# A change to a kernel

A Trainium2 kernel in raw Bass. Each change is traced through the code before it is run; then its result is given, and at the end why.

## The inputs

From the reference program:

~~~python
kernel_name = 'mk_cond_seq_d2_seqx_r4_13ce27'
~~~

The reference program's inputs, by name, type and shape:

~~~text
x: float32 [16, 256, 256]
cond_1024: float32 [16, 256]
mask_BxSxSx11_ik0: int32 [16, 256, 256, 11]
L0_cond_W_self: float32 [256, 512]
L0_cond_b_self: float32 [256]
L0_cond_w_bias: float32 [11]
L0_cond_b_bias: float32 []
L0_cond_Wq: float32 [2, 256, 256]
L0_cond_bq: float32 [2, 256]
L0_cond_Wk: float32 [2, 256, 256]
L0_cond_bk: float32 [2, 256]
L0_cond_Wout: float32 [2, 16, 16, 256]
L0_cond_bout: float32 [2, 256]
L1_cond_mat_qkv_w: float32 [768, 256]
L1_cond_q_bias: float32 [256]
L1_cond_v_bias: float32 [256]
L1_cond_scale_mul: float32 [1, 16, 1, 1]
L1_cond_proj_w: float32 [256, 256]
L1_cond_proj_b: float32 [256]
L1_cond_ada_w: float32 [1536, 256]
L1_cond_ada_b: float32 [1536]
L1_cond_fc1_w: float32 [1024, 256]
L1_cond_fc1_b: float32 [1024]
L1_cond_fc2_w: float32 [256, 1024]
L1_cond_fc2_b: float32 [256]
~~~

## The kernel

This version passes the check below. Parts that the changes do not touch are left out, as marked.

~~~python
from contextlib import ExitStack
import concourse.bass as bass
from concourse import mybir
from concourse.alu_op_type import AluOpType as ALU
F32 = mybir.dt.float32
BF16 = mybir.dt.bfloat16
I32 = mybir.dt.int32
ACT = mybir.ActivationFunctionType
AX_X = mybir.AxisListType.X
P = 128
B, N, F = 16, 256, 256
T = N // P
C2 = F // P
H, HD = 16, 16
HT = P // HD
M, L = 20, 11
G4 = 4 * M
# ... lines 18 to 23 left out
SLOT = 16
NSLOT = 6
KROWS = NSLOT * SLOT
Q_PARTS = (0, 0, 0, 1, 1, 2)
K_PARTS = (0, 1, 2, 0, 1, 0)
def ge(eng, sem, value):
    if not isinstance(value, int) or value > 0:
        eng.wait_ge(sem, value)
# ... lines 32 to 43 left out
def following(f):
    return None if f is None or (isinstance(f, int) and f == B - 1) else f + 1
def build(nc, t):
    with ExitStack() as top:
        def alloc(scope, name, shape, dt=F32):
            return scope.enter_context(nc.sbuf_tensor(name, shape, dt))
        def sems(scope, *names):
            return [scope.enter_context(nc.semaphore(n)) for n in names]
# ... lines 52 to 59 left out
        head_of_row = alloc(top, "head_of_row", [P, HT])
# ... lines 61 to 71 left out
        late_weights, = sems(top, "late_weights")
        LATE = 9 * 16
        with ExitStack() as graph:
# ... lines 75 to 83 left out
            k_all = alloc(graph, "k_all", [P, 2 * C2, B * M])
            v_all = alloc(graph, "v_all", [P, 2 * C2, B * M])
            with ExitStack() as setup:
# ... lines 87 to 96 left out
                x20 = alloc(setup, "x20", [P, C2, B * M])
                nz20 = alloc(setup, "nz20", [P, B * M])
                cond20 = alloc(setup, "cond20", [P, C2, B * M])
                feat20 = alloc(setup, "feat20", [P, C2, B * M])
                scale_in = alloc(setup, "scale_in", [P, H])
                (consts_set, first_in, ada_in, kv_in, small_in, exp_made, sig_made, silu_made, cond_mm,
                 cond_out, sum20_mm, nz_made, cond20_made, feat20_mm, feat20_made, kv_mm, kv_out,
                 ada_mm, ada_out, chain) = sems(
# ... lines 105 to 109 left out
                def _(sp):
# ... lines 111 to 113 left out
                    for k in range(C2):
                        sp.dma_start(x20[:, k, :].rearrange("p (b m) -> p b m", m=M),
                                     t["xT"][k * P:(k + 1) * P, :].rearrange("p (b n) -> p b n", b=B)[:, :, 0:M]
# ... lines 117 to 124 left out
                def _(pool):
# ... lines 126 to 134 left out
                    nc.gpsimd.affine_select(out=head_of_row[:], in_=head_of_row[:], compare_op=ALU.is_ge, fill=0.0,
                                            base=0, pattern=[[-HD, HT]], channel_multiplier=1).then_inc(chain, 1)
                    pool.wait_ge(chain, 3)
                    nc.gpsimd.affine_select(out=head_of_row[:], in_=head_of_row[:], compare_op=ALU.is_ge, fill=0.0,
                                            base=HD - 1, pattern=[[HD, HT]], channel_multiplier=-1).then_inc(consts_set, 1)
# ... lines 140 to 142 left out
                def _(act):
# ... lines 144 to 161 left out
                    for c in range(2 * C2):
                        act.wait_ge(kv_mm, 2 * c + 1)
                        nc.scalar.activation(k_all[:, c, :], ps[:, 4, 0:B * M], ACT.Identity,
                                             bias=b_k[:, c // C2, c % C2:c % C2 + 1]).then_inc(kv_out, 1)
                        act.wait_ge(kv_mm, 2 * c + 2)
                        nc.scalar.activation(v_all[:, c, :], ps[:, 5, 0:B * M], ACT.Copy).then_inc(kv_out, 1)
                @block.vector
                def _(dve):
# ... lines 170 to 173 left out
                    nc.vector.tensor_scalar(b_q[:], b_q[:], float(HD) ** -0.5, None, ALU.mult).then_inc(chain, 1)
# ... lines 175 to 180 left out
                    nc.vector.tensor_tensor(silu[:], condT[:], sig[:], ALU.mult).then_inc(silu_made, 1)
# ... lines 182 to 184 left out
                    nc.vector.tensor_scalar(nz20[:], ps[:, 1, 0:B * M], 0.0, None, ALU.not_equal).then_inc(nz_made, 1)
                    dve.wait_ge(nz_made, 1)
                    dve.wait_ge(cond_out, 1)
                    for k in range(C2):
                        nc.vector.tensor_tensor(cond20[:, k, :].rearrange("p (b m) -> p b m", m=M),
                                                nz20[:].rearrange("p (b m) -> p b m", m=M),
                                                q_cond[:, k, :].unsqueeze(2).broadcast_to([P, B, M]), ALU.mult).then_inc(cond20_made, 1)
                    dve.wait_ge(cond20_made, C2)
                    dve.wait_ge(feat20_mm, 1)
                    for k in range(C2):
                        nc.vector.scalar_tensor_tensor(out=feat20[:, k, :], in0=ps[:, 2 + k, 0:B * M], scalar=b_self[:, k:k + 1],
# ... lines 196 to 202 left out
                def _(pe):
# ... lines 204 to 210 left out
                    for k in range(C2):
                        mm = nc.tensor.matmul(ps[:, 1, 0:B * M], ones[:], x20[:, k, :], start=(k == 0), stop=(k == C2 - 1))
                    mm.then_inc(sum20_mm, 1)
                    for f in range(C2):
                        for k in range(C2):
                            mm = nc.tensor.matmul(ps[:, 2 + f, 0:B * M], w_x[:, k, f * P:(f + 1) * P], x20[:, k, :],
# ... lines 217 to 227 left out
                    for c in range(2 * C2):
                        d, f = c // C2, c % C2
                        for bank, w in ((4, w_k), (5, w_o)):
                            ge(pe, kv_out, 2 * c + bank - 5)
                            for k in range(C2):
                                mm = nc.tensor.matmul(ps[:, bank, 0:B * M], w[:, d, k, f * P:(f + 1) * P], feat20[:, k, :],
                                                      start=(k == 0), stop=(k == C2 - 1))
                            mm.then_inc(kv_mm, 1)
            graph_block(nc, graph, t, alloc, sems, ps, dict(
                x_res=x_res, ident=ident, ones=ones, head_of_row=head_of_row, w_x=w_x, w_q=w_q, b_self=b_self, b_q=b_q,
                b_out_sum=b_out_sum, w_label=w_label, b_label=b_label, q_cond=q_cond, k_all=k_all, v_all=v_all))
        with ExitStack() as attention:
            attention_block(nc, attention, t, alloc, sems, ps, dict(
                x_res=x_res, ident=ident, ident_b=ident_b, neg_half=neg_half, ln_eps=ln_eps, zero=zero, w_qkv=w_qkv, w_proj=w_proj, ada=ada,
                bias_qk=bias_qk, b_v=b_v, b_proj=b_proj, head_scale=head_scale, late_weights=late_weights, LATE=LATE))
        with ExitStack() as ffn:
            ffn_block(nc, ffn, t, alloc, sems, ps, dict(
# ... lines 245 to 247 left out
def graph_block(nc, scope, t, alloc, sems, ps, g):
    x_res, ident, ones, head_of_row = g["x_res"], g["ident"], g["ones"], g["head_of_row"]
    w_x, w_q, b_self, b_q, b_out_sum = g["w_x"], g["w_q"], g["b_self"], g["b_q"], g["b_out_sum"]
    w_label, b_label, q_cond, k_all, v_all = g["w_label"], g["b_label"], g["q_cond"], g["k_all"], g["v_all"]
    E2 = T * 2 * M
# ... lines 253 to 255 left out
    weighted = alloc(scope, "weighted", [P, E2 * L])
    count = alloc(scope, "count", [P, E2])
    no_edge = alloc(scope, "no_edge", [P, E2])
    label_bias = alloc(scope, "label_bias", [P, E2])
    edge_bias = alloc(scope, "edge_bias", [P, 2, T, 2, M])
    nz = alloc(scope, "nz", [P, N])
    cond = alloc(scope, "cond", [P, C2, N])
    qT = alloc(scope, "qT", [P, 2, 2, C2, N])
    k_blocks = alloc(scope, "k_blocks", [P, 2, 2 * C2, HT, M])
    v_masked = alloc(scope, "v_masked", [P, 2 * C2, HT, M])
    v_blocks = alloc(scope, "v_blocks", [G4, 2, H // 2, 64])
    scores = alloc(scope, "scores", [P, 2, 2, T, H, M])
    row_max = alloc(scope, "row_max", [P, 2, T, H])
    total = alloc(scope, "row_sum", [P, 2, T, H])
    inverse = alloc(scope, "row_inverse", [P, 2, T, H])
    weightT = alloc(scope, "weightT", [G4, 2, T, 4, P])
    outT = alloc(scope, "outT", [P, C2, N])
    xT_in, x_arrived, adj_in = (sems(scope, f"{n}_even", f"{n}_odd") for n in ("xT_in", "x_in_arrived", "adj_in"))
    (sums_mm, nz_made, cond_made, feat_mm, feat_out, q_mm, q_out, kb_made, vm_made, vt_mm,
     vb_made, cnt_made, lab_w, lab_made, neg_made, edge_made, aff_mm, aff_out, max_made, shifted, exp_made,
     sum_made, rec_made, norm_made, wT_mm, wT_out, pv_mm, outT_made, out_mm, x_made) = sems(
        scope, "sums_mm", "nz_made_g", "cond_made", "feat_mm", "feat_out", "q_mm", "q_out",
        "kb_made", "vm_made", "vt_mm", "vb_made", "cnt_made", "lab_w", "lab_made", "neg_made", "edge_made",
        "aff_mm", "aff_out", "max_made", "shifted", "exp_made_g", "sum_made", "rec_made", "norm_made", "wT_mm", "wT_out",
        "pv_mm", "outT_made", "out_mm", "x_made")
    block = scope.enter_context(nc.Block())
    def feat_at(b):
        return x_res[:, bass.ds(b * T, T), :]
    @block.sync
    def _(sp):
        def turn(f, b, c, par):
            if f is not None:
                ge(sp, feat_mm, f - 1)
                sp.dma_start(xT[:, par], t["xT"][:, bass.ds(f * N, N)].rearrange("(k p) n -> p k n", p=P)).then_inc(xT_in[par], 16)
                ge(sp, lab_w, f - 1)
                ge(sp, cnt_made, f - 1)
                sp.dma_start(adj[:, par].rearrange("p (t e) -> p t e", t=T),
                             t["adj"][bass.ds(f * N, N), :].rearrange("(t p) e -> p t e", p=P)).then_inc(adj_in[par], 16)
            if b is not None:
                ge(sp, x_made, b - 1)
                sp.dma_start(x_in[:, 1 - par], t["x"][bass.ds(b * N, N), :].rearrange("(t p) f -> p t f", p=P)
                             ).then_inc(x_arrived[1 - par], 16)
        turns(turn, sp, 3)
    @block.gpsimd
    def _(pool):
        own = head_of_row[:].unsqueeze(2).broadcast_to([P, HT, M])
        def shift(b, par, d):
            pool.wait_ge(max_made, 2 * b + d + 1)
            nc.gpsimd.tensor_tensor(scores[:, par, d], scores[:, par, d], row_max[:, d].unsqueeze(3).broadcast_to([P, T, H, M]),
                                    ALU.subtract).then_inc(shifted, 1)
        def normalise(b, par, d):
            pool.wait_ge(rec_made, 2 * b + d + 1)
            nc.gpsimd.tensor_tensor(scores[:, par, d], scores[:, par, d], inverse[:, d].unsqueeze(3).broadcast_to([P, T, H, M]),
# ... lines 309 to 318 stand in the diff
                for k in range(2 * C2):
                    nc.gpsimd.tensor_tensor(k_blocks[:, par, k], k_all[:, k, bass.ds(f * M, M)].unsqueeze(1).broadcast_to([P, HT, M]),
# ... lines 321 to 326 stand in the diff
    @block.scalar
    def _(act):
        def exponentials(b, par, d):
            act.wait_ge(shifted, 2 * b + d + 1)
            nc.scalar.activation(scores[:, par, d], scores[:, par, d], ACT.Exp).then_inc(exp_made, 1)
        def take_queries(f, par, d):
            act.wait_ge(q_mm, 2 * f + d + 1)
            for k in range(C2):
                nc.scalar.activation(qT[:, par, d, k, :], halves(ps, 2 + d)[:, k, :], ACT.Identity,
                                     bias=b_q[:, d, k:k + 1], scale=float(HD) ** -0.5).then_inc(q_out, 1)
        def take_weights(c, d):
            act.wait_ge(wT_mm, 2 * c + d + 1)
            ge(act, pv_mm, c)
            nc.scalar.activation(weightT[:, d], ps[0:G4, 6:8, :].rearrange("p t (c n) -> p t c n", c=4),
                                 ACT.Copy).then_inc(wT_out, 1)
        def turn(f, b, c, par):
            if f is not None:
                act.wait_ge(nz_made, f + 1)
                ge(act, feat_out, f)
                for k in range(C2):
                    nc.scalar.activation(cond[:, k, :], nz[:], ACT.Identity, bias=b_self[:, k:k + 1],
                                         scale=q_cond[:, k, bass.ds(f, 1)]).then_inc(cond_made, 1)
            if c is not None:
                take_weights(c, 0)
                take_weights(c, 1)
            if f is not None:
                take_queries(f, par, 0)
            if b is not None:
                exponentials(b, 1 - par, 0)
                act.wait_ge(vt_mm, 2 * b + 2)
                ge(act, pv_mm, b - 1)
                nc.scalar.activation(v_blocks[:, 1 - par], ps[0:G4, 0, :].rearrange("p (c v) -> p c v", v=64),
                                     ACT.Copy).then_inc(vb_made, 1)
                exponentials(b, 1 - par, 1)
            if f is not None:
                ge(act, aff_mm, 2 * (f - 1))
                take_queries(f, par, 1)
        turns(turn, act, 3)
    @block.vector
    def _(dve):
        def raw_scores(b, par, d):
            dve.wait_ge(edge_made, b + 1)
            dve.wait_ge(aff_mm, 2 * b + d + 1)
            ge(dve, wT_mm, 2 * (b - 2) + d + 1)
            for tt in range(T):
                nc.vector.tensor_tensor(
                    scores[:, par, d, tt], ps[:, 4 + tt, 0:H * M].rearrange("p (h m) -> p h m", m=M),
                    edge_bias[:, par, tt, d, :].unsqueeze(1).broadcast_to([P, H, M]), ALU.add).then_inc(aff_out, 1)
            dve.wait_ge(aff_out, T * (2 * b + d + 1))
            nc.vector.tensor_reduce(row_max[:, d], scores[:, par, d], AX_X, ALU.max).then_inc(max_made, 1)
        def nonzero(f):
            dve.wait_ge(sums_mm, f + 1)
            ge(dve, cond_made, C2 * f)
# ... lines 380 to 384 left out
        def label_products(f, par):
# ... lines 386 to 388 left out
            nc.vector.tensor_tensor(weighted[:].rearrange("p (e l) -> p e l", l=L), edges,
                                    w_label[:].unsqueeze(1).broadcast_to([P, E2, L]), ALU.mult).then_inc(lab_w, 1)
        def label_sums(f, par):
            dve.wait_ge(cnt_made, f + 1)
            nc.vector.tensor_scalar(no_edge[:], count[:], 0.0, NEG, ALU.is_le, ALU.mult).then_inc(neg_made, 1)
# ... lines 394 to 412 left out
        def residual(c, par):
# ... lines 414 to 416 left out
            nc.vector.scalar_tensor_tensor(
                out=x_res[:, bass.ds(c * T, T), :].rearrange("p t f -> p (t f)"), in0=ps[:, 0, :], scalar=0.0,
# ... lines 419 to 443 left out
    def _(pe):
        def raw_scores(b, par, d):
# ... lines 446 to 448 left out
            if d == 0:
                pe.wait_ge(nz_made, B if following(b) is None else b + 2)
                pe.wait_ge(vm_made, 2 * C2 * (b + 1))
                ge(pe, x_made, b - 1)
            else:
                pe.wait_ge(vt_mm, 2 * b + 1)
            for tt in range(T):
                for k in range(C2):
                    mm = nc.tensor.matmul(ps[:, 4 + tt, k * HT * M:(k + 1) * HT * M], qT[:, par, d, k, tt * P:(tt + 1) * P],
# ... lines 458 to 480 left out
        def values_transposed(b, j):
            for k in range(2 * C2):
                o = (2 * k + j) * 64
                mm = nc.tensor.transpose(ps[0:G4, 0, o:o + 64],
                                         v_masked[64 * j:64 * j + 64, k, 4 * j:4 * j + 4].rearrange("p h m -> p (h m)"),
                                         ident[64 * j:64 * j + 64, 64 * j:64 * j + 64])
            mm.then_inc(vt_mm, 1)
# ... lines 488 to 528 left out
                values_transposed(b, 1)
            if c is not None:
                output_channels(c, par, B if f is None else f + 1)
            if f is not None:
                queries(f, 1)
            if c is not None:
                output_tokens(c, B if b is None else b + 1)
        turns(turn, pe, 3)
def norm_stats(nc, x_res, b, stats, stats_made):
    for tt in range(T):
        nc.vector.bn_stats(stats[:, tt, :], x_res[:, bass.ds(b * T + tt, 1), :].rearrange("p a f -> p (a f)")).then_inc(stats_made, 1)
def norm_moments(nc, stats, mean_var, mv_made):
    for tt in range(T):
        nc.vector.bn_aggr(mean_var[:, tt, :], stats[:, tt, :]).then_inc(mv_made, 1)
def norm_root(pool, nc, b, mean_var, g, var_eps, rstd, mv_made, eps_made, rstd_made):
    pool.wait_ge(mv_made, T * (b + 1))
    nc.gpsimd.tensor_tensor(var_eps[:], mean_var[:, :, 1], g["ln_eps"][:], ALU.add).then_inc(eps_made, 1)
    pool.wait_ge(eps_made, b + 1)
    nc.gpsimd.tensor_tensor(rstd[:], var_eps[:], g["neg_half"][:], ALU.pow).then_inc(rstd_made, 1)
def attention_block(nc, scope, t, alloc, sems, ps, g):
    x_res, ident, ident_b = g["x_res"], g["ident"], g["ident_b"]
    w_qkv, w_proj, ada, bias_qk = g["w_qkv"], g["w_proj"], g["ada"], g["bias_qk"]
    b_v, b_proj, head_scale = g["b_v"], g["b_proj"], g["head_scale"]
    HH = T * 2 * H
    parts_dram = nc.dram_tensor("parts_dram", (2, HT, 3, HD, C2 * N), BF16, kind="Internal").ap()
    stats = alloc(scope, "stats", [P, T, 6])
    mean_var = alloc(scope, "mean_var", [P, T, 2])
    var_eps = alloc(scope, "var_eps", [P, T])
    rstd = alloc(scope, "rstd", [P, T])
    x_hat = alloc(scope, "x_hat", [P, T, F])
    x1T = alloc(scope, "x1T", [P, 2, C2, N])
    qk = alloc(scope, "qk", [P, T, 2 * F])
    squares = alloc(scope, "squares", [P, T, 2 * F])
    sum_sq = alloc(scope, "sum_sq", [P, HH])
    minus_half = alloc(scope, "minus_half", [P, HH])
    root = [alloc(scope, f"root{i}", [P, HH]) for i in range(2)]
    root_sq = alloc(scope, "root_sq", [P, HH])
    root_err = alloc(scope, "root_err", [P, HH])
    qkn = alloc(scope, "qkn", [P, T, 2 * F])
    parts = alloc(scope, "parts", [P, 2, 3, C2 * N], BF16)
    rest = alloc(scope, "rest", [P, 2, C2 * N])
    q_stack = alloc(scope, "q_stack", [KROWS + 1, 2, H, N], BF16)
    k_stack = alloc(scope, "k_stack", [KROWS + 1, 2, H, N], BF16)
    v_ones = alloc(scope, "v_ones", [P, 2, T, H, 2 * HD])
    neg_max = alloc(scope, "neg_max", [P, T, H], BF16)
    neg_maxT = alloc(scope, "neg_maxT", [HT, 2, N], BF16)
    probsT = alloc(scope, "probsT", [P, 4, 1024])
    o_sumsT = alloc(scope, "o_sumsT", [P, 2, 2 * N])
    denom = alloc(scope, "denom", [P, T, H])
    o_tok = alloc(scope, "o_tok", [P, T, F])
    oT = alloc(scope, "oT", [P, C2, N])
    projT = alloc(scope, "projT", [P, C2, N])
    b_gated = alloc(scope, "b_gated", [P, C2, B])
# ... lines 582 to 593 stand in the diff
    ROW_GROUPS = 16
    FIRST = (0, 0, 0, 0, 0, 2, 3, 6, 8, 11, 14)
    def groups(b, s):
        return () if b is None else range(FIRST[s], FIRST[s + 1])
    def late_groups(c, s):
        return range(FIRST[SLOTS] + s, FIRST[SLOTS] + s + 1) if c is not None and FIRST[SLOTS] + s < ROW_GROUPS else ()
    def group_bank(n):
        return 3 + (n if n < 10 else n + 1) % 3
    def maxima_bank(i):
        return 3 + (10, 17)[i] % 3
    @block.sync
    def _(sp):
        def max_row(b, par, i):
            sp.wait_ge(m_out, 2 * b + i + 1)
            sp.dma_start(q_stack[KROWS:KROWS + 1, par, HT * i:HT * (i + 1)], neg_maxT[:, i, :]).then_inc(m_row_in[i], 16)
        def turn(f, b, c, d, par):
            if c is not None:
                max_row(c, par, 1)
            if f is not None:
                ge(sp, stack_in, f * (9 * 16))
                for part, made in enumerate((high_made, mid_made, low_made)):
                    for w in range(2):
                        sp.wait_ge(made, 2 * f + w + 1)
                        sp.dma_start(parts_dram[w, :, part], parts[:, w, part]).then_inc(parts_out, 16)
            if b is not None:
                max_row(b, 1 - par, 0)
            if f is not None:
                sp.wait_ge(parts_out, 6 * 16 * (f + 1))
                ge(sp, st_mm, f * 8 - 8)
                def rows(stack, at, n):
                    return stack[at * SLOT:(at + n) * SLOT, par].rearrange("p (h c) n -> p h (c n)", c=C2)
                def whole(w, part, n):
                    return parts_dram[w, :, part:part + n].rearrange("h a d x -> (a d) h x")
                for slot, part in enumerate(Q_PARTS):
                    sp.dma_start(rows(q_stack, slot, 1), whole(0, part, 1)).then_inc(stack_in, 16)
                for slot, n in ((0, 3), (3, 2), (5, 1)):
                    sp.dma_start(rows(k_stack, slot, n), whole(1, 0, n)).then_inc(stack_in, 16)
# ... lines 631 to 640 stand in the diff
            if ahead is not None:
                norm_root(pool, nc, ahead, mean_var, g, var_eps, rstd, mv_made, eps_made, rstd_made)
            if f is not None:
                for w in range(2):
                    pool.wait_ge(mid_made, 2 * f + w + 1)
                    nc.gpsimd.tensor_tensor(parts[:, w, 2, :], rest[:, w, :], parts[:, w, 1, :], ALU.subtract).then_inc(low_made, 1)
        turns(turn, pool, 4)
    @block.scalar
    def _(act):
        def shift_scale(n, par):
            act.wait_ge(xt_mm, n + 1)
            ge(act, v_mm, n - 1)
            for k in range(C2):
                nc.scalar.activation(x1T[:, par, k, :], halves(ps, 1)[:, k, :], ACT.Identity,
                                     bias=ada[:, 4 * C2 + k, bass.ds(n, 1)],
                                     scale=ada[:, 2 * C2 + k, bass.ds(n, 1)]).then_inc(x1_out, 1)
        def square(f, tt):
            act.wait_ge(qk_out, T * f + tt + 1)
            ge(act, ss_made, T * f)
            nc.scalar.activation(squares[:, tt, :], qk[:, tt, :], ACT.Square).then_inc(sq_made, 1)
        def take_v(b, par):
# ... lines 662 to 668 stand in the diff
            act.wait_ge(m_mm, 2 * b + i + 1)
            ge(act, m_row_in[i], 16 * b)
            nc.scalar.activation(neg_maxT[:, i, :], ps[0:HT, maxima_bank(i), 0:N // 2].bitcast(BF16), ACT.Copy).then_inc(m_out, 1)
        def probabilities(c, s):
            act.wait_ge(st_mm, 8 * c + s + 1)
            ge(act, pv_mm, 4 * c + s // 2 - 1)
            nc.scalar.activation(probsT[:, s % 4, :], ps[:, 6:8, :].rearrange("p a n -> p (a n)"),
                                 ACT.Exp).then_inc(exp_made, 1)
        def take_sums(c, i):
            act.wait_ge(pv_mm, 4 * c + 2 * i + 2)
            ge(act, otok_mm, c)
            nc.scalar.activation(o_sumsT[:, i, :], ps[:, 2, :], ACT.Copy).then_inc(os_out, 1)
        def add_bias_v(d):
            act.wait_ge(ot_mm, d + 1)
            ge(act, proj_mm, d)
            for k in range(C2):
                nc.scalar.activation(oT[:, k, :], halves(ps, 0)[:, k, :], ACT.Identity, bias=b_v[:, k:k + 1]).then_inc(ot_out, 1)
        def gate(d):
            act.wait_ge(proj_mm, d + 1)
            ge(act, res_mm, d)
            if isinstance(d, int):
                ge(act, gated_bias, C2)
            for k in range(C2):
                nc.scalar.activation(projT[:, k, :], halves(ps, 1)[:, k, :], ACT.Identity, bias=b_gated[:, k, bass.ds(d, 1)],
                                     scale=ada[:, k, bass.ds(d, 1)]).then_inc(proj_out, 1)
        def turn(f, b, c, d, par):
            for s in range(SLOTS):
                if c is not None and s < 8:
                    probabilities(c, s)
                if f is not None and s < 2:
                    square(f, s)
                if c is not None and s == 2:
                    take_maxima(c, par, 1)
                if b is not None and s == 2:
                    take_v(b, 1 - par)
                if d is not None and s == 4:
                    add_bias_v(d)
                if f is not None and s == 5:
                    ge(act, parts_out, 6 * 16 * f)
                    for w in range(2):
                        act.wait_ge(qkt_mm, 2 * f + w + 1)
                        nc.scalar.activation(parts[:, w, 0, :], ps[:, 1 - w, :], ACT.Copy).then_inc(high_made, 1)
                if c is not None and s == 6:
                    take_sums(c, 0)
                if f is not None and s == 6:
                    for w in range(2):
                        act.wait_ge(rest_made, 2 * f + w + 1)
                        nc.scalar.activation(parts[:, w, 1, :], rest[:, w, :], ACT.Copy).then_inc(mid_made, 1)
                if d is not None and s == 7:
                    gate(d)
                if b is not None and s == 8:
                    take_maxima(b, 1 - par, 0)
            if following(f) is not None:
# ... lines 722 to 727 left out
    def _(dve):
        def normalise(n):
            dve.wait_ge(rstd_made, n + 1)
            ge(dve, xt_mm, n)
            for tt in range(T):
                nc.vector.tensor_scalar(x_hat[:, tt, :], x_res[:, bass.ds(n * T + tt, 1), :].rearrange("p a f -> p (a f)"),
                                        mean_var[:, tt, 0:1], rstd[:, tt:tt + 1], ALU.subtract, ALU.mult).then_inc(xhat_made, 1)
# ... lines 735 to 741 left out
            dve.wait_ge(root_step, f * STEPS + n)
        def sum_squares(f, tt):
            dve.wait_ge(sq_made, T * f + tt + 1)
            nc.vector.tensor_reduce(sum_sq[:, tt * 2 * H:(tt + 1) * 2 * H], squares[:, tt].rearrange("p (h d) -> p h d", d=HD), AX_X,
                                    ALU.add).then_inc(ss_made, 1)
        def first_guess(f):
            dve.wait_ge(ss_made, T * (f + 1))
            link(f, 1, nc.vector.tensor_scalar(sum_sq[:], sum_sq[:], NORM_EPS2, None, ALU.max))
            nc.vector.tensor_scalar(minus_half[:], sum_sq[:], -0.5, None, ALU.mult).then_inc(root_step, 1)
            link(f, 3, nc.vector.tensor_scalar(root[0][:].bitcast(I32), sum_sq[:].bitcast(I32), 1, None, ALU.arith_shift_right))
            link(f, 4, nc.vector.tensor_scalar(root[1][:].bitcast(I32), root[0][:].bitcast(I32), -1.0, SEED, ALU.mult, ALU.add))
        def newton(f, n):
            old, new = root[(n + 1) % 2], root[n % 2]
            link(f, 3 * n + 5, nc.vector.tensor_tensor(root_sq[:], old[:], old[:], ALU.mult))
            link(f, 3 * n + 6, nc.vector.tensor_tensor(root_err[:], root_sq[:], minus_half[:], ALU.mult))
            link(f, 3 * n + 7, nc.vector.scalar_tensor_tensor(out=new[:], in0=root_err[:], scalar=1.5, in1=old[:],
                                                              op0=ALU.add, op1=ALU.mult))
        def unit_qk(f):
            norm = root[0]
            by = norm[:].rearrange("p (t w h) -> p t w h", t=T, w=2)
            link(f, STEPS, nc.vector.tensor_tensor(by[:, :, 0, :], by[:, :, 0, :], head_scale[:].unsqueeze(1).broadcast_to([P, T, H]),
                                                   ALU.mult))
            ge(dve, qkt_mm, 2 * f)
            nc.vector.tensor_tensor(qkn[:].rearrange("p t (h d) -> p (t h) d", d=HD), qk[:].rearrange("p t (h d) -> p (t h) d", d=HD),
                                    norm[:].unsqueeze(2).broadcast_to([P, HH, HD]), ALU.mult).then_inc(qkn_made, 1)
        def maxima(b, n):
            if n == 0:
                ge(dve, m_mm, 2 * b)
            dve.wait_ge(s_mm, ROW_GROUPS * b + n + 1)
            pair, tt = n // 2, n % 2
            nc.vector.tensor_reduce(neg_max[:, tt, 2 * pair:2 * pair + 2], halves(ps, group_bank(n)), AX_X, ALU.max,
                                    negate=True).then_inc(max_made, 1)
        def rests(f):
            for w in range(2):
                dve.wait_ge(high_made, 2 * f + w + 1)
                ge(dve, low_made, 2 * f)
                nc.vector.tensor_tensor(rest[:, w, :], ps[:, 1 - w, :], parts[:, w, 0, :], ALU.subtract).then_inc(rest_made, 1)
        def divide(d):
            dve.wait_ge(otok_mm, d + 1)
            places = ps[:, 0:2, :].rearrange("p t (g d) -> p t g d", d=2 * HD)
            nc.vector.reciprocal(denom[:], places[:, :, :, HD]).then_inc(den_made, 1)
            dve.wait_ge(den_made, d + 1)
            ge(dve, ot_mm, d)
            for tt in range(T):
                nc.vector.tensor_tensor(o_tok[:, tt, :].rearrange("p (c h d) -> p h c d", c=C2, d=HD),
                                        places[:, tt, :, 0:HD].rearrange("p (h c) d -> p h c d", c=C2),
                                        denom[:, tt, :].rearrange("p (h c) -> p h c", c=C2).unsqueeze(3).broadcast_to([P, HT, C2, HD]),
                                        ALU.mult).then_inc(otok_made, 1)
        def residual(d):
            dve.wait_ge(res_mm, d + 1)
            x = x_res[:, bass.ds(d * T, T), :].rearrange("p t f -> p (t f)")
            nc.vector.tensor_tensor(x, ps[:, 0, :], x, ALU.add).then_inc(res_made, 1)
        norm_stats(nc, x_res, 0, stats, stats_made)
# ... lines 795 to 800 stand in the diff
        def turn(f, b, c, d, par):
            ahead = following(f)
            for s in range(SLOTS):
                for n in late_groups(c, s):
                    maxima(c, n)
                if f is not None and s < 2:
                    take_qk(f, s)
                if f is not None and s == 1:
                    sum_squares(f, 0)
                if ahead is not None and s == 5:
                    norm_stats(nc, x_res, ahead, stats, stats_made)
                    dve.wait_ge(stats_made, T * (f + 2))
                if f is not None and s == 3:
                    newton(f, 0)
                    newton(f, 1)
                for n in groups(b, s):
                    maxima(b, n)
                if f is not None and s == 2:
                    sum_squares(f, 1)
                    first_guess(f)
                if d is not None and s == 3:
                    divide(d)
                if f is not None and s == 3:
                    newton(f, 2)
                    unit_qk(f)
                if f is not None and s == 5:
                    rests(f)
                if ahead is not None and s == 5:
                    norm_moments(nc, stats, mean_var, mv_made)
                if ahead is not None and s == 7:
                    normalise(ahead)
                if d is not None and s == 8:
                    residual(d)
        turns(turn, dve, 4)
    @block.tensor
    def _(pe):
        pe.wait_ge(g["late_weights"], g["LATE"])
        def norm_transposed(n, d):
            pe.wait_ge(xhat_made, T * (n + 1))
            if d is not None:
                pe.wait_ge(proj_out, C2 * (d + 1))
            else:
                ge(pe, rest_made, 2 * n - 1)
            for tt in range(T):
                for k in range(C2):
                    mm = nc.tensor.transpose(halves(ps, 1)[:, k, tt * P:(tt + 1) * P], x_hat[:, tt, k * P:(k + 1) * P], ident[:])
            mm.then_inc(xt_mm, 1)
        def make_qk(f, par, tt):
            pe.wait_ge(x1_out, C2 * (f + 1))
            if tt == 0:
                ge(pe, res_made, f - 3)
                if isinstance(f, int):
                    ge(pe, rest_made, 2 * f)
            for k in range(C2):
                mm = nc.tensor.matmul(ps[:, tt, :], x1T[:, par, k, tt * P:(tt + 1) * P], w_qkv[:, k, 0:2 * F],
                                      start=(k == 0), stop=(k == C2 - 1))
            mm.then_inc(qk_mm, 1)
        def make_v(b, par, f):
            if f is not None:
                pe.wait_ge(qk_out, T * f + 1)
            else:
                ge(pe, res_made, b - 2)
            for tt in range(T):
                for k in range(C2):
                    mm = nc.tensor.matmul(halves(ps, 0)[:, tt, :], x1T[:, par, k, tt * P:(tt + 1) * P], w_qkv[:, k, 2 * F:3 * F],
                                          start=(k == 0), stop=(k == C2 - 1))
            mm.then_inc(v_mm, 1)
        def row_scores(b, par, n):
            if n == 0:
                pe.wait_ge(stack_in, 9 * 16 * (b + 1))
            if n == 12:
                pe.wait_ge(m_out, 2 * b + 1)
            elif n == 2:
                ge(pe, m_out, 2 * b)
            else:
                ge(pe, max_made, ROW_GROUPS * b + n - (1 if n < 2 or 10 <= n <= 11 else 2))
            pair, tt = n // 2, n % 2
            for j in range(2):
                mm = nc.tensor.matmul(halves(ps, group_bank(n))[:, j, :],
                                      q_stack[0:KROWS, par, 2 * pair + j, tt * P:(tt + 1) * P], k_stack[0:KROWS, par, 2 * pair + j, :],
                                      start=True, stop=True)
            mm.then_inc(s_mm, 1)
        def max_transposed(b, i):
            pe.wait_ge(max_made, ROW_GROUPS * b + 8 * (i + 1))
            for tt in range(T):
                mm = nc.tensor.transpose(ps[0:HT, maxima_bank(i), tt * P // 2:(tt + 1) * P // 2].bitcast(BF16),
                                         neg_max[:, tt, HT * i:HT * (i + 1)], ident_b[:])
            mm.then_inc(m_mm, 1)
        def split_qk(f, d):
            pe.wait_ge(qkn_made, f + 1)
            for w in range(2):
                if w == 1:
                    ge(pe, v_out, f)
                    if d is not None:
                        pe.wait_ge(ot_out, C2 * (d + 1))
                for tt in range(T):
                    for k in range(C2):
                        mm = nc.tensor.transpose(halves(ps, 1 - w)[:, k, tt * P:(tt + 1) * P],
# ... lines 899 to 904 stand in the diff
            for j in range(2):
                place = 2 * s + j
                for kt in range(T):
                    mm = nc.tensor.matmul(ps[:, 6 + j, kt * N:(kt + 1) * N], k_stack[:, par, place, kt * P:(kt + 1) * P],
                                          q_stack[:, par, place, :], start=True, stop=True)
            mm.then_inc(st_mm, 1)
        def values(c, par, hg):
            if hg % 2 == 0:
                ge(pe, os_out, 2 * c + hg // 2)
            pe.wait_ge(exp_made, 8 * c + 2 * hg + 2)
            for kt in range(T):
                for j in range(4):
                    place = 4 * hg + j
                    mm = nc.tensor.matmul(halves(ps, 2)[32 * j:32 * j + 32, hg % 2, :],
                                          v_ones[:, par, kt, HT * (place % 2) + place // 2, :],
                                          probsT[:, (2 * hg + j // 2) % 4, (j % 2) * 2 * N + kt * N:(j % 2) * 2 * N + (kt + 1) * N],
                                          start=(kt == 0), stop=(kt == T - 1))
            mm.then_inc(pv_mm, 1)
        def output_tokens(d, f):
            pe.wait_ge(os_out, 2 * (d + 1))
            pe.wait_ge(v_out, min(d + 3, B) if isinstance(d, int) else d + 3)
            if f is not None:
                pe.wait_ge(qk_out, T * (f + 1))
            else:
                pe.wait_ge(rest_made, 2 * B)
                ge(pe, res_made, d)
                ge(pe, proj_out, C2 * d)
            for tt in range(T):
                for hg in range(4):
                    o = (hg % 2) * N + tt * P
                    mm = nc.tensor.transpose(ps[:, tt, hg * P:(hg + 1) * P], o_sumsT[:, hg // 2, o:o + P], ident[:])
            mm.then_inc(otok_mm, 1)
        def output_channels(d):
            pe.wait_ge(otok_made, T * (d + 1))
            for tt in range(T):
                for k in range(C2):
                    mm = nc.tensor.transpose(halves(ps, 0)[:, k, tt * P:(tt + 1) * P], o_tok[:, tt, k * P:(k + 1) * P], ident[:])
            mm.then_inc(ot_mm, 1)
        def project(d, f):
            pe.wait_ge(ot_out, C2 * (d + 1))
            if f is not None:
                pe.wait_ge(rest_made, 2 * f + 1)
            for m in range(C2):
                for k in range(C2):
                    mm = nc.tensor.matmul(halves(ps, 1)[:, m, :], w_proj[:, k, m * P:(m + 1) * P], oT[:, k, :],
                                          start=(k == 0), stop=(k == C2 - 1))
            mm.then_inc(proj_mm, 1)
        def residual(d, f):
            pe.wait_ge(proj_out, C2 * (d + 1))
            if f is not None:
                pe.wait_ge(rest_made, 2 * (f + 1))
            for tt in range(T):
                for k in range(C2):
                    mm = nc.tensor.transpose(ps[:, 0, (C2 * tt + k) * P:(C2 * tt + k + 1) * P], projT[:, k, tt * P:(tt + 1) * P],
                                             ident[:])
            mm.then_inc(res_mm, 1)
# ... lines 961 to 992 left out
def ffn_block(nc, scope, t, alloc, sems, ps, g):
# ... lines 994 to 997 left out
    mean_var = alloc(scope, "mean_var_f", [P, T, 2])
    var_eps = alloc(scope, "var_eps_f", [P, T])
    rstd = alloc(scope, "rstd_f", [P, T])
# ... lines 1001 to 1005 left out
    (stats_made, mv_made, eps_made, rstd_made, xhat_made, xt_mm, x2_out, fc1_mm, gelu_made, fc2_mm, outT_made, out_mm,
     result_made) = sems(
        scope, "stats_made_f", "mv_made_f", "eps_made_f", "rstd_made_f", "xhat_made_f", "xt_mm_f", "x2_out", "fc1_mm",
        "gelu_made", "fc2_mm", "outT_made_f", "out_mm_f", "result_made")
    stored = sems(scope, "stored_even", "stored_odd")
    block = scope.enter_context(nc.Block())
    @block.sync
    def _(sp):
        def turn(f, b, c, par):
            if c is not None:
                sp.wait_ge(result_made, c + 1)
                sp.dma_start(t["out"][bass.ds(c * N, N), :].rearrange("(t p) f -> p t f", p=P),
# ... lines 1018 to 1022 left out
    def _(pool):
        norm_root(pool, nc, 0, mean_var, g, var_eps, rstd, mv_made, eps_made, rstd_made)
        def turn(f, b, c, par):
            if following(f) is not None:
                norm_root(pool, nc, following(f), mean_var, g, var_eps, rstd, mv_made, eps_made, rstd_made)
        turns(turn, pool, 3)
    @block.scalar
    def _(act):
        def shift_scale(n):
            act.wait_ge(xt_mm, n + 1)
            ge(act, fc1_mm, DT // 2 * n)
            for k in range(C2):
                nc.scalar.activation(x2T[:, k, :], halves(ps, 0)[:, k, :], ACT.Identity, bias=ada[:, 5 * C2 + k, bass.ds(n, 1)],
                                     scale=ada[:, 3 * C2 + k, bass.ds(n, 1)]).then_inc(x2_out, 1)
# ... lines 1037 to 1050 left out
    def _(dve):
        def normalise(n):
            dve.wait_ge(rstd_made, n + 1)
            ge(dve, xt_mm, n)
            for tt in range(T):
                nc.vector.tensor_scalar(x_hat[:, tt, :], x_res[:, bass.ds(n * T + tt, 1), :].rearrange("p a f -> p (a f)"),
                                        mean_var[:, tt, 0:1], rstd[:, tt:tt + 1], ALU.subtract, ALU.mult).then_inc(xhat_made, 1)
        def turn(f, b, c, par):
# ... lines 1059 to 1062 left out
            if c is not None:
                dve.wait_ge(fc2_mm, c + 1)
                ge(dve, out_mm, c)
                for k in range(C2):
                    nc.vector.tensor_scalar(outT[:, k, :], halves(ps, 5)[:, k, :], b_fc2[:, k:k + 1],
                                            ada[:, C2 + k, bass.ds(c, 1)], ALU.add, ALU.mult).then_inc(outT_made, 1)
            if ahead is not None:
                norm_moments(nc, stats, mean_var, mv_made)
            if c is not None:
                dve.wait_ge(out_mm, c + 1)
                ge(dve, stored[par], loads(c, par) - 16)
                nc.vector.tensor_tensor(result[:, par, :], ps[:, 6, :],
                                        x_res[:, bass.ds(c * T, T), :].rearrange("p t f -> p (t f)"), ALU.add).then_inc(result_made, 1)
# ... lines 1076 to 1079 left out
        norm_moments(nc, stats, mean_var, mv_made)
# ... lines 1081 to 1129 left out
def kernel(x, cond_1024, mask_BxSxSx11_ik0, L0_cond_W_self, L0_cond_b_self, L0_cond_w_bias, L0_cond_b_bias, L0_cond_Wq,
# ... lines 1131 to 1141 left out
    adj = np.stack([mask[:, :, :M, :], np.swapaxes(mask[:, :M, :, :], 1, 2)], axis=2)
    arrays = {
        "x": flat, "xT": flat.T, "adj": adj.reshape(B * N, 2 * M * L), "condT": np.asarray(cond_1024).T,
# ... lines 1145 to 1164 left out
~~~

## The check

Each version is built for the chip and then run in the instruction-level simulator with its race detector on. The run must end, and the outputs must be finite and agree with the reference within bounds. A version can fail by a data race, a semaphore race, a deadlock, NaN or inf, wrong values, a read of memory that it has not written, or a refusal by the build. The simulator fills memory that was never written with NaN and refuses most reads of bytes that still belong to an earlier tile.

## Change 1, to the kernel above

~~~diff
--- before.py
+++ after.py
@@ -309,10 +309,6 @@
                                     ALU.mult).then_inc(norm_made, 1)
         def turn(f, b, c, par):
             if b is not None:
-                ge(pool, vt_mm, 2 * b)
-                for k in range(2 * C2):
-                    nc.gpsimd.tensor_tensor(v_masked[:, k], v_all[:, k, bass.ds(b * M, M)].unsqueeze(1).broadcast_to([P, HT, M]),
-                                            own, ALU.mult).then_inc(vm_made, 1)
                 shift(b, 1 - par, 0)
             if f is not None:
                 ge(pool, aff_mm, 2 * (f - 1))
@@ -321,6 +317,12 @@
                                             own, ALU.mult).then_inc(kb_made, 1)
             if b is not None:
                 shift(b, 1 - par, 1)
+            if f is not None:
+                ge(pool, vt_mm, 2 * f)
+                for k in range(2 * C2):
+                    nc.gpsimd.tensor_tensor(v_masked[:, k], v_all[:, k, bass.ds(f * M, M)].unsqueeze(1).broadcast_to([P, HT, M]),
+                                            own, ALU.mult).then_inc(vm_made, 1)
+            if b is not None:
                 normalise(b, 1 - par, 0)
                 normalise(b, 1 - par, 1)
         turns(turn, pool, 3)
@@ -582,12 +584,12 @@
     (stats_made, mv_made, eps_made, rstd_made, xhat_made, xt_mm, x1_out, qk_mm, qk_out, v_mm, v_out, sq_made, ss_made,
      root_step, qkn_made, qkt_mm, high_made, rest_made, mid_made, low_made, parts_out, stack_in, s_mm, max_made, m_mm, m_out,
      m_low_in, m_high_in, st_mm, exp_made, pv_mm, os_out, otok_mm, den_made, otok_made, ot_mm, ot_out, proj_mm, proj_out,
-     res_mm, res_made, consts, gated_bias) = sems(
+     res_mm, res_made, ones_set, gated_bias) = sems(
         scope, "stats_made", "mv_made", "eps_made", "rstd_made", "xhat_made", "xt_mm", "x1_out", "qk_mm", "qk_out", "v_mm",
         "v_out", "sq_made", "ss_made", "root_step", "qkn_made", "qkt_mm", "high_made", "rest_made", "mid_made", "low_made",
         "parts_out", "stack_in", "s_mm", "max_made_a", "m_mm", "m_out", "m_low_in", "m_high_in", "st_mm", "exp_made_a",
         "pv_mm_a", "os_out", "otok_mm", "den_made", "otok_made", "ot_mm", "ot_out", "proj_mm", "proj_out", "res_mm",
-        "res_made", "consts", "gated_bias")
+        "res_made", "ones_set", "gated_bias")
     m_row_in = (m_low_in, m_high_in)
     block = scope.enter_context(nc.Block())
     SLOTS = 10
@@ -631,10 +633,6 @@
         turns(turn, sp, 4)
     @block.gpsimd
     def _(pool):
-        nc.gpsimd.memset(v_ones[:], 1.0).then_inc(consts, 1)
-        pool.wait_ge(consts, 1)
-        nc.gpsimd.memset(k_stack[KROWS:KROWS + 1], 1.0).then_inc(consts, 1)
-        pool.wait_ge(consts, 2)
         norm_root(pool, nc, 0, mean_var, g, var_eps, rstd, mv_made, eps_made, rstd_made)
         def turn(f, b, c, d, par):
             ahead = following(f)
@@ -662,7 +660,7 @@
             act.wait_ge(v_mm, b + 1)
             ge(act, pv_mm, 4 * (b - 1))
             if isinstance(b, int):
-                ge(act, consts, 2)
+                ge(act, ones_set, 1)
             nc.scalar.activation(v_ones[:, par, :, :, 0:HD], halves(ps, 0).rearrange("p t (h d) -> p t h d", d=HD),
                                  ACT.Copy).then_inc(v_out, 1)
         def take_maxima(b, par, i):
@@ -795,6 +793,8 @@
         dve.wait_ge(stats_made, T)
         norm_moments(nc, stats, mean_var, mv_made)
         normalise(0)
+        nc.vector.memset(v_ones[:], 1.0).then_inc(ones_set, 1)
+        nc.vector.memset(k_stack[KROWS:KROWS + 1], 1.0).then_inc(ones_set, 1)
         dve.wait_ge(g["late_weights"], g["LATE"])
         for k in range(C2):
             nc.vector.tensor_scalar(b_gated[:, k, :], ada[:, k, :], b_proj[:, k:k + 1], None, ALU.mult).then_inc(gated_bias, 1)
@@ -899,6 +899,8 @@
                                                  qkn[:, tt, w * F + k * P:w * F + (k + 1) * P], ident[:])
                 mm.then_inc(qkt_mm, 1)
         def col_scores(c, par, s):
+            if isinstance(c, int) and c == 0 and s == 0:
+                pe.wait_ge(ones_set, 2)
             if s % 4 == 0:
                 pe.wait_ge(m_row_in[s // 4], 16 * (c + 1))
             ge(pe, exp_made, 8 * c + s)
~~~

### Trace

1. The hunks, in order.
 - Pool, graph turn: the `v_masked` products leave the `b` part. They used `bass.ds(b * M, M)` and `ge(pool, vt_mm, 2 * b)`.
 - Pool, graph turn: the products return after `shift(b, 1 - par, 1)` in an `f` part, with `f * M` and `ge(pool, vt_mm, 2 * f)`. Semaphores are `vm_made` and `vt_mm`.
 - Attention: semaphore `consts` becomes `ones_set`, in the unpacking and in the name list.
 - Pool prologue: two memsets (`v_ones`, `k_stack` row 96) and the waits `consts` 1 and 2 are removed.
 - ACT `take_v`: `consts` 2 becomes `ones_set` 1.
 - DVE prologue: both memsets are added after `normalise(0)`, each raising `ones_set` by 1, with no wait between.
 - PE `col_scores`: `ones_set` 2 is awaited when `c` is the integer 0 and `s` is 0.

2. Counts of `vm_made`. Each graph gives 2*C2 = 4 increments. Turn 0 has f=0 and b=None, so Pool writes graph 0's values and `vm_made` reaches 4. Turn 1 has f=1, b=0, and PE waits `vm_made >= 2 * C2 * (b + 1)` = 4, which is already supplied. At b=7 PE waits for 32, supplied in the turn where f=7. At b=15 it waits for 64, supplied at f=15, the last front turn. No graph is skipped or written twice.

3. Can Pool overwrite the single `v_masked` while PE still reads it? In the turn with f=1, Pool waits `vt_mm >= 2`. `values_transposed` raises `vt_mm` once per call on its last transpose, and two calls serve a graph (`vt_mm >= 2 * b + 2` in ACT's turn agrees). So 2 means both halves of graph 0 were read. MATMULs complete in program order, so the final transpose's increment covers all four of the call. For f=8 the wait is 16, and for f=15 it is 30. Each equals twice the number of graphs already transposed. The overwrite is ordered by `ge(pool, vt_mm, 2 * f)`. At f=0 no earlier reader exists.

4. Does PE see the right graph, now that production runs a turn ahead? Pool's write for f=b+1 requires `vt_mm` 2(b+1), which PE can only raise after its own `vm_made` wait of 4(b+1). The producer therefore cannot pass 4(b+1) before PE has met that wait. This also leaves the `vm_made` wait with one possible set of increments. The position of `values_transposed(b, 0)` is left out; `pe.wait_ge(vt_mm, 2 * b + 1)` in `raw_scores` at d=1 agrees with it lying after the d=0 wait.

5. Is there a cycle through the new blocking point? In a turn with both f and b, Pool stops at `vt_mm >= 2(b+1)` before `normalise(b)`. PE must reach `values_transposed(b, 1)` without `norm_made` of graph b. Weights of graph b are transposed only when b has become c, one turn later, because `take_weights(c, ...)` and `output_channels(c, ...)` are c-stage. The Pool results PE could need earlier in the turn are `k_blocks` and `vm_made` for b and `norm_made` for c, and all of them are issued before the stop. ACT's order also fits. `exponentials(b, 0)` needs `shift(b, 0)`, already done. Then ACT waits `vt_mm` 2b+2, which comes from PE. Then it runs `exponentials(b, 1)`, whose shift is done. DVE's `max_made` for b comes from `aff_mm` and needs `wT_mm` of graph b-2. That graph's weights were normalised two turns back. No edge returns to Pool's `normalise(b)`. PE's left-out lines could only be judged by stage, and the printed c-stage naming supports this.

6. In the removed first position Pool wrote `v_masked` before `shift(b, 0)`. The only wait that left was on `vt_mm`, and `shift` has its own `max_made` wait. `normalise` has `rec_made`. None of these borrowed the `vt_mm` wait. The `tensor_tensor` operands remain `v_all`, `own` and `v_masked`, all in SBUF, with f*M+M at most 320 = B*M. `v_all` was filled by ACT in the setup block, before the graph block, and turn 0 reads nothing later than that.

7. The memsets on DVE. `v_ones` is fp32 in SBUF and `k_stack[96:97]` is one bf16 partition starting at a quadrant boundary. Both are legal writes. They touch disjoint bytes, so the missing wait between them creates no overlap. Of the old Pool waits, the first separated those two memsets and the second stood between the `k_stack` memset and `norm_root`.

8. Can ACT overwrite `v_ones[..., 0:HD]` before the memset lands? `take_v(0)` awaits `ones_set` 1. DVE is a strict FIFO and the first increment rides on the `v_ones` memset, so value 1 means exactly that memset. The second increment, from `k_stack`, lies behind it on the same queue. The full memset covers both parities, so `take_v(1)` is safe as well. The threshold 1 is enough for this reader because ACT never touches `k_stack`.

9. Who protects row 96 of `k_stack`? Formerly ACT's wait for 2 reached PE transitively; that is gone. The first reader of row 96 is `col_scores`, whose operand is `k_stack[:, par, place, ...]`; `row_scores` stops at KROWS. For c=0, s=0 PE now waits for 2. Is c=0 an integer there? `gate(d)` guards `gated_bias` with `isinstance(d, int)`, and d=0 comes one turn after c=0. That guard is written for an integer d, so the unrolled turns appear to reach d=0 and hence c=0. The body of `turns` is left out. Later c on PE follow in program order after that wait, and both parities were set by one memset. The SP copies into `k_stack` cover rows 0 to 95 and do not meet row 96.

10. PE's read of the ones columns in `values`. It waits `exp_made`, raised by ACT in the turn with c=0. ACT's `take_v(0)`, with its `ones_set` wait, lies one turn earlier on that FIFO. The chain memset, `take_v`, exponentials, PE holds.

11. DVE deadlock? The memsets need nothing. They follow `normalise(0)`, which needs `rstd_made` 1 from Pool's `norm_root`, and Pool now starts that sooner. ACT first asks for `ones_set` in turn 1 and PE in turn 2. DVE passes the memsets before either.

12. Names. `consts` is replaced in every printed use, and the Python tuple and string list keep equal length. A use in the left-out attention lines cannot be seen. The buffers are unchanged, so no space sum arises.

13. Weighing. No race, count error or cycle was found. The riskiest new access is PE's first read of `k_stack` row 96, closed by `pe.wait_ge(ones_set, 2)`. Next is the early rewrite of `v_masked`, closed by `ge(pool, vt_mm, 2 * f)`. The remaining doubt lies in the left-out PE order and in `turns`. The forecast is that the version passes.

Verdict before the run: it passes the check (chance of passing: 88 in 100).

### Result

The version passed the check.

## Why change 1 passed

A near version failed with a semaphore race:

~~~text
SemaphoreRace: Pool (I-2348) waits for semaphore $198 consts >= 1, which can be met by DVE (I-3161) (incremented it to 1) and also by Pool (I-2346) (incremented it to 2): on hardware the wait may pass after either.
~~~

From that version to this one:

~~~diff
--- before.py
+++ after.py
@@ -585,10 +585,10 @@
      root_step, qkn_made, qkt_mm, high_made, rest_made, mid_made, low_made, parts_out, stack_in, s_mm, max_made, m_mm, m_out,
      m_low_in, m_high_in, st_mm, exp_made, pv_mm, os_out, otok_mm, den_made, otok_made, ot_mm, ot_out, proj_mm, proj_out,
-     res_mm, res_made, consts, gated_bias) = sems(
+     res_mm, res_made, ones_set, gated_bias) = sems(
         scope, "stats_made", "mv_made", "eps_made", "rstd_made", "xhat_made", "xt_mm", "x1_out", "qk_mm", "qk_out", "v_mm",
         "v_out", "sq_made", "ss_made", "root_step", "qkn_made", "qkt_mm", "high_made", "rest_made", "mid_made", "low_made",
         "parts_out", "stack_in", "s_mm", "max_made_a", "m_mm", "m_out", "m_low_in", "m_high_in", "st_mm", "exp_made_a",
         "pv_mm_a", "os_out", "otok_mm", "den_made", "otok_made", "ot_mm", "ot_out", "proj_mm", "proj_out", "res_mm",
-        "res_made", "consts", "gated_bias")
+        "res_made", "ones_set", "gated_bias")
     m_row_in = (m_low_in, m_high_in)
     block = scope.enter_context(nc.Block())
@@ -635,7 +635,4 @@
     def _(pool):
         norm_root(pool, nc, 0, mean_var, g, var_eps, rstd, mv_made, eps_made, rstd_made)
-        pool.wait_ge(rstd_made, 1)
-        nc.gpsimd.memset(k_stack[KROWS:KROWS + 1], 1.0).then_inc(consts, 1)
-        pool.wait_ge(consts, 1)
         def turn(f, b, c, d, par):
             ahead = following(f)
@@ -664,5 +661,5 @@
             ge(act, pv_mm, 4 * (b - 1))
             if isinstance(b, int):
-                ge(act, consts, 2)
+                ge(act, ones_set, 1)
             nc.scalar.activation(v_ones[:, par, :, :, 0:HD], halves(ps, 0).rearrange("p t (h d) -> p t h d", d=HD),
                                  ACT.Copy).then_inc(v_out, 1)
@@ -797,5 +794,6 @@
         norm_moments(nc, stats, mean_var, mv_made)
         normalise(0)
-        nc.vector.memset(v_ones[:], 1.0).then_inc(consts, 1)
+        nc.vector.memset(v_ones[:], 1.0).then_inc(ones_set, 1)
+        nc.vector.memset(k_stack[KROWS:KROWS + 1], 1.0).then_inc(ones_set, 1)
         dve.wait_ge(g["late_weights"], g["LATE"])
         for k in range(C2):
@@ -902,4 +900,6 @@
                 mm.then_inc(qkt_mm, 1)
         def col_scores(c, par, s):
+            if isinstance(c, int) and c == 0 and s == 0:
+                pe.wait_ge(ones_set, 2)
             if s % 4 == 0:
                 pe.wait_ge(m_row_in[s // 4], 16 * (c + 1))
~~~

The easiest place to break is the counting of the ones memsets, which are now waited on at two thresholds. `ones_set` has two printed increments, both on DVE: first `memset(v_ones[:], 1.0)`, then `memset(k_stack[KROWS:KROWS + 1], 1.0)`. The Trainium skill's TensorE page calls DVE strict FIFO, so ACT's `ge(act, ones_set, 1)` can be met only by the `v_ones` memset. PE's `pe.wait_ge(ones_set, 2)` needs both, before the first `k_stack[:, par, place, ...]` read that includes row 96.

The near version split the memsets. Pool raised `consts` for `k_stack` and then ran `pool.wait_ge(consts, 1)`, while DVE raised the same `consts` for `v_ones`. The message names exactly this: the wait of Pool (I-2348) could be met by DVE (I-3161) or by Pool (I-2346). The deciding rule comes from the message: a wait must not be satisfiable by either of two unordered increments. Moving both increments to one queue and removing Pool's wait ends the ambiguity.

In the kernel before the change both increments came from Pool, separated by `pool.wait_ge(consts, 1)`.

The early `v_masked` rewrite is held by `ge(pool, vt_mm, 2 * f)`: 2 at f=1 and 30 at f=15. PE's demand `2 * C2 * (b + 1)` ends at 64, which matches 16 graphs of 4 products.

On a chip. No chip run of this version is shown, and a pass in the simulator leaves that open.

The trace in hindsight. The forecast was right. Step 8 decided it: both increments ride on DVE, so value 1 can mean only the `v_ones` memset. Steps 3 and 4 closed the moved `v_masked` products with correct counts. Step 9 inferred from the `gated_bias` guard that c=0 is an integer, because the body of `turns` is left out. Steps 4 and 5 placed PE's transposes and weight work by stage, and step 12 could not see the left-out attention lines. The pass shows no deadlock, race or missing name from those lines in the simulator. It does not by itself show that the integer guard fired.

To carry over. When initialising writes move to another engine, list every increment of their semaphore by engine, and check that each wait value can be reached by only one set of them. Then check that a lowered threshold still covers what that reader touches, and that the other buffer's reader has its own wait or one that reaches it transitively.
